# A change to a kernel

A Trainium2 kernel in raw Bass. Each change is traced through the code before it is run; then its result is given, and at the end why.

## The inputs

From the reference program:

~~~python
kernel_name = 'mk_adj_ffn_d4_adj_r2_bf01b6'
~~~

The reference program's inputs, by name, type and shape:

~~~text
x: float32 [64, 128, 128]
adj: int32 [64, 128, 128]
L0_gnn_Wq: float32 [128, 128]
L0_gnn_Wk: float32 [128, 128]
L0_gnn_Wv: float32 [128, 128]
L0_gnn_ln1_w: float32 [128]
L0_gnn_ln1_b: float32 [128]
L0_gnn_W1: float32 [128, 128]
L0_gnn_b1: float32 [128]
L0_gnn_ln2_w: float32 [128]
L0_gnn_ln2_b: float32 [128]
L0_gnn_W2: float32 [128, 128]
L0_gnn_b2: float32 [128]
L0_gnn_lnf_w: float32 [128]
L0_gnn_lnf_b: float32 [128]
L0_ffn_Wg: float32 [128, 8]
L0_ffn_bg: float32 [8]
L0_ffn_W1: float32 [8, 128, 512]
L0_ffn_b1: float32 [8, 512]
L0_ffn_W2: float32 [8, 512, 128]
L0_ffn_b2: float32 [8, 128]
L1_gnn_W_w: float32 [128, 128]
L1_gnn_W_b: float32 [128]
L1_gnn_Q_w: float32 [128, 128]
L1_gnn_Q_b: float32 [128]
L1_gnn_K_w: float32 [128, 128]
L1_gnn_K_b: float32 [128]
L1_ffn_gate_w: float32 [128, 8]
L1_ffn_gate_b: float32 [8]
L1_ffn_w1: float32 [8, 128, 512]
L1_ffn_b1: float32 [8, 512]
L1_ffn_w2: float32 [8, 512, 128]
L1_ffn_b2: float32 [8, 128]
L2_gnn_W: float32 [128, 128]
L2_gnn_a: float32 [256, 1]
L2_ffn_Wg: float32 [8, 128]
L2_ffn_bg: float32 [8]
L2_ffn_W1: float32 [8, 512, 128]
L2_ffn_b1: float32 [8, 512]
L2_ffn_W2: float32 [8, 128, 512]
L2_ffn_b2: float32 [8, 128]
L3_gnn_a0: float32 [128]
L3_gnn_a1: float32 [128]
L3_gnn_a2: float32 [128]
L3_gnn_a3: float32 [128]
L3_ffn_Wg: float32 [128, 8]
L3_ffn_bg: float32 [8]
L3_ffn_W1: float32 [8, 128, 256]
L3_ffn_b1: float32 [8, 256]
L3_ffn_W2: float32 [8, 256, 128]
L3_ffn_b2: float32 [8, 128]
~~~

## The kernel

This version passes the check below. Parts that the changes do not touch are left out, as marked.

~~~python
from contextlib import ExitStack
import numpy as np
import concourse.bass as bass
from concourse import mybir
from concourse.alu_op_type import AluOpType as ALU
F32 = mybir.dt.float32
BF16 = mybir.dt.bfloat16
I32 = mybir.dt.int32
U8 = mybir.dt.uint8
ACT = mybir.ActivationFunctionType
AX = mybir.AxisListType
P = 128
GRAPHS = 64
TOKENS = GRAPHS * P
GB = 4
BC = GB * P
U = 4
UG = U // 2
HG = UG * GB
GT = 2 * HG
LAYERS = 4
HALVES = GRAPHS // HG
E = 8
CAP = max(1, -(-5 * TOKENS // (4 * E)))
EPS = 1e-5
NEG_ADD = -1.0e9
NEG_HIDE = -1.0e30
BIGGEST = 3.0e38
FLT_MAX = float(np.finfo(np.float32).max)
LEAK = 0.2
NEG_BIG_RAW = -9.0e15 / LEAK
SCALE = float(P) ** -0.5
NEWTON = 0.703952253
NEWTON_ONE = 0.703952253 * 2.38924456
NEWTON_TWO = 1.5000003
MAGIC = float(0x5F1FFFF9 + 7 * (1 << 22))
IDS = 8
QUAD = 4
HID = [512, 512, 512, 256]
TOPK = [2, 1, 2, 2]
SIDE = [0, 0, 0, 1, 1, 1, 2, 2]
SIDES = max(SIDE) + 1
FIRST = [SIDE.index(s) for s in range(SIDES)]
LAST = [HALVES - 1 - SIDE[::-1].index(s) for s in range(SIDES)]
SIDE_TOKENS = [SIDE.count(s) * HG * P for s in range(SIDES)]
RS = max(SIDE_TOKENS) + P
XROWS = E * RS + E * P
TILES = [[-(-(n * k // P + E - 1) // IDS) * IDS for n in SIDE_TOKENS] for k in TOPK]
TMAX = max(max(t) for t in TILES)
JN = max(SIDE_TOKENS) // P
LAYER_TILES = [sum(t) for t in TILES]
C_ID, C_TRI, C_EBASE, C_PRIO, C_J, C_LE, C_T = np.cumsum([0, P, P, E, E, JN, E * E]).tolist()
C_N = C_T + TMAX
def constants():
    c = np.zeros((P, C_N), np.float32)
    p = np.arange(P)[:, None]
    c[:, C_ID:C_ID + P] = np.eye(P)
    c[:, C_TRI:C_TRI + P] = p < np.arange(P)[None, :]
    c[:, C_EBASE:C_EBASE + E] = np.arange(E) * RS
    c[:, C_PRIO:C_PRIO + E] = E - np.arange(E)
    c[:, C_J:C_J + JN] = np.arange(JN) * P
    c[:, C_LE:C_LE + E * E] = (np.arange(E)[None, :] <= np.arange(E)[:, None]).reshape(1, E * E)
    c[:, C_T:C_T + TMAX] = np.arange(TMAX)
    return c
class Sems:
    def __init__(self, nc):
        self.nc, self.by = nc, {}
    def __getitem__(self, name):
        if name not in self.by:
            self.by[name] = self.nc.alloc_semaphore(name)
        return self.by[name]
BLOCKS = GRAPHS // GB
STARTS = {
    "y_used": BLOCKS, "sr": BLOCKS, "k": BLOCKS, "k_ps": BLOCKS,
    "prod": 2 * BLOCKS, "kinds": 2 * BLOCKS,
    "s0": 3 * BLOCKS, "s1": 3 * BLOCKS, "s2": 3 * BLOCKS, "s3": 3 * BLOCKS, "filled": 3 * BLOCKS,
    "s0_ps": 3 * BLOCKS, "s1_ps": 3 * BLOCKS, "s2_ps": 3 * BLOCKS, "s3_ps": 3 * BLOCKS,
    "xa0": 3 * BLOCKS, "xa1": 3 * BLOCKS, "xa2": 3 * BLOCKS, "xa3": 3 * BLOCKS,
    "ln_in_shift": HALVES,
}
class Half:
    def __init__(self, h):
        self.h, self.k, self.n = h, h // HALVES, h % HALVES
        self.it, self.group = h // 2, h % 2
        self.us = range(self.group * UG, self.group * UG + UG)
        self.cols = slice(self.group * HG, (self.group + 1) * HG)
        self.graphs = slice(self.n * HG, (self.n + 1) * HG)
        self.block = {u: self.it * U + u + 1 for u in self.us}
        self.last = self.block[self.us[-1]]
        self.half = h + 1
        self.loaded = 16 * (self.it + 1)
        self.side = SIDE[self.n]
        self.old = h >= 2
    def dram(self, u):
        return self.n * UG + u % UG
class Woven:
    def __init__(self, *programs):
        self.programs = [[next(steps, None), n, steps] for n, steps in enumerate(programs)]
    def run(self):
        while True:
            left = [p for p in self.programs if p[0] is not None]
            if not left:
                return
            first = min(left, key=lambda p: p[:2])
            first[0] = next(first[2], None)
class Counter:
    def __init__(self):
        self.n = 0
    def up(self):
        self.n += 1
        return self.n
class Chain:
    def __init__(self, eng, sem):
        self.eng, self.sem, self.n = eng, sem, 0
    def done(self, ins):
        self.n += 1
        ins.then_inc(self.sem, 1)
        return self.n
    def wait(self, n):
        self.eng.wait_ge(self.sem, n)
def g4(ap):
    return ap.rearrange("p (g c) -> p g c", g=GB)
def wide(ap, n=P):
    return ap.unsqueeze(2).to_broadcast([ap.shape[0], ap.shape[1], n])
def rows(ap, n=GB):
    return ap.unsqueeze(1).to_broadcast([ap.shape[0], n, ap.shape[1]])
def sent(T, turns):
    return 16 * GB * (sum(TOPK[:T.k]) * (HALVES // 2) + TOPK[T.k] * turns)
def sends_landed(eng, S, T, u):
    if T.old:
        eng.wait_ge(S[f"sent{u}"], sent(T, T.n // 2))
def norm_dve(v, S, T, R, chain, start, end, x, eps, shifted, out, ready, B=None):
    B = B or R.B
    st = B.stats[:, T.cols, :]
    b = {n: B.small[n][:, T.cols] for n in B.small}
    step = (end - start) / 14
    time = Counter()
    def done(ins):
        n = chain.done(ins)
        yield start + step * time.up()
        chain.wait(n)
    for j, tile in enumerate(graphs_of(T, x)):
        if j == HG // 2:
            yield start + step * time.up()
        last = v.bn_stats(st[:, j, :], tile)
    yield from done(last)
    v.tensor_tensor(b["sum"], st[:, :, 1], st[:, :, 4], ALU.add)
    v.tensor_tensor(b["dif"], st[:, :, 1], st[:, :, 4], ALU.subtract)
    yield from done(v.tensor_tensor(b["cv"], st[:, :, 2], st[:, :, 5], ALU.add))
    yield from done(v.scalar_tensor_tensor(b["d2"], b["dif"], 0.25 * P, b["dif"], ALU.mult, ALU.mult))
    yield from done(v.scalar_tensor_tensor(b["ve"], b["d2"], P * eps, b["cv"], ALU.add, ALU.add))
    yield from done(v.tensor_scalar(b["y0"].bitcast(I32), b["ve"].bitcast(I32), -0.5, MAGIC, ALU.mult, ALU.add))
    yield from done(v.tensor_tensor(b["g"], b["y0"], b["y0"], ALU.mult))
    yield from done(v.scalar_tensor_tensor(b["r0"], b["g"], -NEWTON / P, b["ve"], ALU.mult, ALU.mult))
    yield from done(v.scalar_tensor_tensor(b["y1"], b["r0"], NEWTON_ONE, b["y0"], ALU.add, ALU.mult))
    yield from done(v.tensor_tensor(b["g"], b["y1"], b["y1"], ALU.mult))
    yield from done(v.scalar_tensor_tensor(b["r1"], b["g"], -0.5 / P, b["ve"], ALU.mult, ALU.mult))
    yield from done(v.scalar_tensor_tensor(b["rstd"], b["r1"], NEWTON_TWO, b["y1"], ALU.add, ALU.mult))
    v.scalar_tensor_tensor(b["shift"], b["sum"], -0.5, b["rstd"], ALU.mult, ALU.mult).then_inc(S[shifted], 1)
    yield start + step * time.up()
    v.wait_ge(S[shifted], T.half)
    u = T.us[0]
    if ready == "send_ready":
        sends_landed(v, S, T, u)
    for g in range(GB):
        c = slice(u * GB + g, u * GB + g + 1)
        last = v.tensor_scalar(out[u][:, g, :], x[u][:, g * P:(g + 1) * P], B.rstd[:, c], B.shift[:, c], ALU.mult, ALU.add)
    last.then_inc(S[ready + "_dve"], 1)
    yield end
def xn_of(R):
    return [g4(x) for x in R.xn]
def ln_apply_act(a, S, T, out, x, shifted, ready, B):
    a.wait_ge(S[shifted], T.half)
    u = T.us[-1]
    for g in range(GB):
        c, j = slice(g * P, (g + 1) * P), u * GB + g
        to = out[u][:, g, :] if len(out[u].shape) == 3 else out[u][:, c]
        last = a.activation(to, x[u][:, c], ACT.Identity, bias=B.shift[:, j:j + 1], scale=B.rstd[:, j:j + 1])
    last.then_inc(S[ready + "_act"], 1)
def either(S, T, name, u):
    return S[name + ("_dve" if u == T.us[0] else "_act")], T.half
def graphs_of(T, tiles):
    return [tiles[u][:, g * P:(g + 1) * P] for u in T.us for g in range(GB)]
class Views:
    pass
def route_transpose_pe(pe, S, T, R):
    if T.h:
        pe.wait_ge(S["ranks_read"], T.half - 1)
    if T.h + 1 < LAYERS * HALVES and (T.h + 1) // HALVES == 3:
        pe.wait_ge(S["s3"], T.last + UG)
    for u in T.us:
        pe.wait_ge(*either(S, T, "send_ready", u))
        for g in range(GB):
            last = pe.transpose(R.ps[u][:, g * P:(g + 1) * P], R.send[u][:, g, :], R.ident)
        last.then_inc(S["fT_ps"], 1)
def route_logits_pe(pe, S, T, R):
    for u in T.us:
        pe.wait_ge(S["fT"], T.block[u])
        for g in range(GB):
            last = pe.matmul(R.ps[u][:, g * E:(g + 1) * E], R.tT[u][:, g * P:(g + 1) * P], R.wg[T.k],
                             start=True, stop=True)
        last.then_inc(S["logit_ps"], 1)
def ranks(T, R):
    return R.ps[(T.us[0] + UG) % U][:, 0:HG * E]
def so_far(T, R):
    return R.ps[(T.us[0] + UG) % U][:, HG * E:HG * E + E]
def route_rank_pe(pe, S, T, R):
    if T.h + 1 < HALVES:
        pe.wait_ge(S["h3n_dve"], T.half + 1)
    elif T.h + 1 < LAYERS * HALVES:
        pe.wait_ge(S["mixed"], T.last + 1)
    pe.wait_ge(S["chosen"], T.half)
    rank, chosen, before = ranks(T, R), R.chosen[:, T.cols, :], R.before_b[T.group]
    pe.matmul(rank, R.tri_b, chosen.rearrange("p j e -> p (j e)"), start=True, stop=False)
    pe.matmul(rank.rearrange("p (j e) -> p j e", e=E), R.ones_b, rows(before, HG), start=False, stop=False)
    for j in range(HG - 1):
        last = pe.matmul(rank[:, (j + 1) * E:].rearrange("p (j e) -> p j e", e=E), R.ones_b,
                         rows(chosen[:, j, :], HG - 1 - j), start=False, stop=(j == HG - 2))
    if T.n in LAST:
        pe.matmul(so_far(T, R), R.ones_b, before, start=True, stop=False)
        for j in range(HG):
            last = pe.matmul(so_far(T, R), R.ones_b, chosen[:, j, :], start=False, stop=(j == HG - 1))
    last.then_inc(S["rank_ps"], 1)
def route_copies_act(a, S, T, R):
    for u in T.us:
        a.wait_ge(S["fT_ps"], T.block[u])
        a.activation(R.tT[u], R.ps[u], ACT.Copy).then_inc(S["fT"], 1)
def route_exp_act(a, S, T, R):
    if T.k == 3:
        return
    a.wait_ge(S["gap"], T.half)
    gap, ex = (R.gap[:, T.cols], R.ex[:, T.cols]) if TOPK[T.k] == 2 else (R.gap8[:, T.cols, :], R.ex8[:, T.cols, :])
    a.activation(ex, gap, ACT.Exp).then_inc(S["gap_exp"], 1)
def send_act(a, S, T, R, shifted):
    sends_landed(a, S, T, T.us[-1])
    ln_apply_act(a, S, T, [g4(x) for x in R.send_flat], R.xw, shifted, "send_ready", R.B)
def route_views(T, R):
    V = Views()
    c = T.cols
    V.logit, V.logit2, V.t8, V.slot8, V.gap8, V.ex8, V.chosen = (
        x[:, c, :] for x in (R.logit, R.logit2, R.t8, R.slot8, R.gap8, R.ex8, R.chosen))
    V.best, V.gap, V.ex, V.den = (x[:, c] for x in (R.best, R.gap, R.ex, R.den))
    V.top, V.pos = R.top[:, :, c], [R.choice[:, i, T.graphs, :] for i in range(2)]
    V.w, V.slot = R.w[:, :, T.graphs], R.slot[:, :, T.graphs]
    return V
def logits_read_pe(pe, S, T):
    if T.old:
        pe.wait_ge(S["logit"], T.last - U)
def route_logits_dve(v, S, T, R):
    for u in T.us:
        v.wait_ge(S["logit_ps"], T.block[u])
        v.tensor_tensor(R.logit[:, u * GB:(u + 1) * GB, :], R.ps[u][:, 0:GB * E].rearrange("p (g e) -> p g e", e=E),
                        rows(R.bg[T.k]), ALU.add).then_inc(S["logit"], 1)
def route_choose_dve(v, S, T, R, chain, start, end):
    two, V = TOPK[T.k] == 2, route_views(T, R)
    step = (end - start) / (12 if two else 6)
    time = Counter()
    def done(ins):
        n = chain.done(ins)
        yield start + step * time.up()
        chain.wait(n)
    v.wait_ge(S["logit"], T.last)
    for c in range(TOPK[T.k]):
        lg = V.logit if c == 0 else V.logit2
        yield from done(v.tensor_reduce(V.top[:, c, :], lg, axis=AX.X, op=ALU.max))
        yield from done(v.tensor_tensor(V.t8, lg, wide(V.top[:, c, :], E), ALU.is_equal))
        yield from done(v.tensor_tensor(V.t8, V.t8, rows(R.prio, HG), ALU.mult))
        yield from done(v.tensor_reduce(V.best, V.t8, axis=AX.X, op=ALU.max))
        yield from done(v.tensor_tensor(V.pos[c], V.t8, wide(V.best, E), ALU.is_equal))
        if c == 0 and two:
            yield from done(v.scalar_tensor_tensor(V.logit2, V.pos[0], -BIGGEST, V.logit, ALU.mult, ALU.add))
    if T.n == 0:
        R.before_at = chain.done(v.memset(R.before, 0.0))
    chain.wait(R.before_at)
    v.tensor_copy(R.before_b[T.group], R.before)
    if two:
        v.tensor_tensor(V.chosen, V.pos[0], V.pos[1], ALU.add).then_inc(S["chosen"], 1)
    else:
        v.tensor_copy(V.chosen, V.pos[0]).then_inc(S["chosen"], 1)
    if two and T.k != 3:
        v.tensor_tensor(V.gap, V.top[:, 1, :], V.top[:, 0, :], ALU.subtract).then_inc(S["gap"], 1)
    if not two:
        v.tensor_tensor(V.gap8, V.logit, wide(V.top[:, 0, :], E), ALU.subtract).then_inc(S["gap"], 1)
    v.wait_ge(S["chosen"], T.half)
    yield from done(v.tensor_reduce(R.turn_count, V.chosen.rearrange("p j e -> p e j"), axis=AX.X, op=ALU.add))
    R.before_at = chain.done(v.tensor_tensor(R.before, R.before, R.turn_count, ALU.add))
def rank_dve(v, S, T, R):
    V = route_views(T, R)
    v.wait_ge(S["rank_ps"], T.half)
    rank = ranks(T, R).rearrange("p (j e) -> p j e", e=E)
    if TOPK[T.k] == 1:
        v.scalar_tensor_tensor(V.t8, rank, float(CAP), V.pos[0], ALU.is_lt, ALU.mult)
    if T.n in LAST:
        R.total_at[T.side] = R.chains[T.k].done(v.tensor_copy(R.total[T.side], so_far(T, R)))
    if T.side:
        R.chains[T.k].wait(R.base_at[T.side])
    v.tensor_tensor(V.slot8, rank, rows(R.ebase[T.side], HG), ALU.add).then_inc(S["ranks_read"], 1)
def route_rows_dve(v, S, T, R, chain, start, end):
    two, V = TOPK[T.k] == 2, route_views(T, R)
    step = (end - start) / (5 if two else 6)
    time = Counter()
    def done(ins):
        n = chain.done(ins)
        yield start + step * time.up()
        chain.wait(n)
    if T.k != 3:
        v.wait_ge(S["gap_exp"], T.half)
    v.wait_ge(S["ranks_read"], T.half)
    if not two:
        v.tensor_reduce(V.best, V.t8, axis=AX.X, op=ALU.add)
        yield from done(v.tensor_reduce(V.den, V.ex8, axis=AX.X, op=ALU.add))
        yield from done(v.reciprocal(V.w[:, 0, :], V.den))
        yield from done(v.tensor_tensor(V.w[:, 0, :], V.w[:, 0, :], V.best, ALU.mult))
    elif T.k != 3:
        yield from done(v.tensor_scalar(V.den, V.ex, 1.0, None, ALU.add))
        yield from done(v.reciprocal(V.w[:, 0, :], V.den))
        v.tensor_tensor(V.w[:, 1, :], V.ex, V.w[:, 0, :], ALU.mult)
    if two:
        v.tensor_tensor(V.logit2, V.pos[1], V.slot8, ALU.mult)
    yield from done(v.tensor_tensor(V.logit, V.pos[0], V.slot8, ALU.mult))
    if two:
        v.tensor_reduce(V.den, V.logit2, axis=AX.X, op=ALU.add)
    yield from done(v.tensor_reduce(V.best, V.logit, axis=AX.X, op=ALU.add))
    if two:
        v.tensor_copy(V.slot[:, 1, :], V.den)
    v.tensor_copy(V.slot[:, 0, :], V.best).then_inc(S["routed"], 1)
def route_pool(g, S, T, R):
    g.wait_ge(S["routed"], T.half)
    for u in T.us:
        g.wait_ge(*either(S, T, "send_ready", u))
        for c in range(TOPK[T.k]):
            for j in range(GB):
                n = T.n * HG + (u - T.us[0]) * GB + j
                g.indirect_dma_start(R.xbuf[T.side], bass.IndirectOffsetOnAxis(ap=R.slot[:, c, n:n + 1], axis=0),
                                     R.send[u][:, j, :], None).then_inc(S[f"sent{u}"], 16)
def gather_pool(g, S, T, R):
    k = T.k - 1
    R.tiles.stored(g, S, k, T.side)
    g.wait_ge(S["placed"], k * SIDES + T.side + 1)
    for u in T.us:
        if T.old:
            g.wait_ge(S["y_used"], T.block[u] - U)
        y = R.yin[u][:, 0:GB * TOPK[k] * P].rearrange("p (g c d) -> p g c d", g=GB, c=TOPK[k])
        for j in range(GB):
            for c in range(TOPK[k]):
                n = T.n * HG + (u - T.us[0]) * GB + j
                g.indirect_dma_start(y[:, j, c, :], None, R.ybuf[k % 2][T.side][0:TILES[k][T.side] * P, :],
                                     bass.IndirectOffsetOnAxis(ap=R.slot_y[:, c, n:n + 1], axis=0)).then_inc(S[f"y{u}"], 16)
def gathered(eng, S, T, u):
    k = T.k - 1
    eng.wait_ge(S[f"y{u}"], 16 * GB * (sum(TOPK[:k]) * (HALVES // 2) + TOPK[k] * (T.n // 2 + 1)))
def block_rows(ap, block):
    return ap[block:block + 1, :, :].rearrange("b p c -> p (b c)")
WINDOWS = [[(5.35, 7.4), (8.3, 10.4), (10.42, 12.8)]] * 3 + [[(5.35, 7.45), (8.3, 9.8), (10.3, 12.0)]]
RELOAD = 12.85
FINISH = [(31.65, 32.0), (32.1, 32.9), (32.5, 33.0), (33.95, 34.25), (34.3, 34.6), (34.7, 35.0), (36.1, 36.4), (36.5, 36.8)]
def load_x(s, S, T, R):
    for u in T.us:
        if T.old and T.h - 2 < HALVES:
            s.wait_ge(S["xT_ps"], T.block[u] - U)
            s.wait_ge(S["xb"], T.block[u] - U)
        elif T.old:
            s.wait_ge(S["y_used"], T.block[u] - U)
        if T.k:
            s.wait_ge(S[f"stored{u}"], T.loaded - 16 * (HALVES // 2))
        s.dma_start(R.xin[u], block_rows(R.xres if T.k else R.x_dram, T.dram(u))).then_inc(S[f"x{u}"], 16)
def load_adj(s, S, T, R):
    for u in T.us:
        if T.old:
            s.wait_ge(S["adj_used"], T.block[u] - U)
        s.dma_start(R.adj[u], block_rows(R.adj_dram, T.dram(u))).then_inc(S[f"adj{u}"], 16)
def loads_sync(s, S, T, R):
    if T.k < LAYERS:
        yield T.h - 1.7
        load_x(s, S, T, R)
        yield T.h - 1.0
        load_adj(s, S, T, R)
    else:
        yield FINISH[T.n][0] - 0.05
        load_x(s, S, T, R)
def mask_pool(g, S, T, R, op):
    for u in T.us:
        g.wait_ge(S[f"adj{u}"], T.loaded)
        if T.old:
            g.wait_ge(S["s_ps"], T.block[u] - U)
        g.tensor_scalar(R.mask[u], R.adj[u], 0.0, None, op).then_inc(S["adj_used"], 1)
def residual_dve(v, S, T, R):
    k = T.k - 1
    for u in T.us:
        v.wait_ge(S[f"x{u}"], T.loaded)
        v.wait_ge(S[f"stored{u}"], T.loaded - 16)
    v.wait_ge(S["send_ready_act"], min(T.half - 2, LAYERS * HALVES))
    chain = R.chains[min(T.k, LAYERS - 1)]
    if TOPK[k] == 1:
        for u in T.us:
            chain.wait(R.finite_at[u])
            v.tensor_tensor(R.xw[u], R.xin[u], R.yin[u][:, 0:BC], ALU.add).then_inc(S["y_used"], 1)
    else:
        first = {}
        for c in range(2):
            for u in T.us:
                y = R.yin[u].rearrange("p (g c d) -> p g c d", g=GB, c=2)
                if c == 0:
                    gathered(v, S, T, u)
                else:
                    chain.wait(first[u])
                if k == 3:
                    last = v.tensor_tensor(g4(R.xw[u]), g4((R.xin, R.xw)[c][u]), y[:, :, c, :], ALU.add)
                else:
                    for g in range(GB):
                        n = T.n * HG + (u - T.us[0]) * GB + g
                        cs = slice(g * P, (g + 1) * P)
                        last = v.scalar_tensor_tensor(R.xw[u][:, cs], y[:, g, c, :], R.w[:, c, n:n + 1], (R.xin, R.xw)[c][u][:, cs],
                                                      ALU.mult, ALU.add)
                if c == 0:
                    first[u] = chain.done(last)
                else:
                    last.then_inc(S["y_used"], 1)
    v.wait_ge(S["y_used"], T.last)
def transpose_pe(pe, S, T, R, src, ready, out):
    for u in T.us:
        for r in ready:
            pe.wait_ge(S[r], T.block[u])
        for g in range(GB):
            last = pe.transpose(R.ps[u][:, g * P:(g + 1) * P], src[u][:, g * P:(g + 1) * P], R.ident)
        last.then_inc(S[out], 1)
def transpose_shared_pe(pe, S, T, R, src, ready, out):
    for u in T.us:
        pe.wait_ge(*either(S, T, ready, u))
        for g in range(GB):
            last = pe.transpose(R.ps[u][:, g * P:(g + 1) * P], src[u][:, g * P:(g + 1) * P], R.ident)
        last.then_inc(S[out], 1)
def matmul_wide(pe, S, T, R, w, rhs, ready, out):
    for u in T.us:
        for r in ready:
            pe.wait_ge(S[r], T.block[u])
        pe.matmul(R.ps[u], w, rhs[u], start=True, stop=True).then_inc(S[out], 1)
def matmul_graphs(pe, S, T, R, lhs, rhs, ready, out, row=None, bank=lambda u: u, hide=None):
    for u in T.us:
        ps = R.ps[bank(u)]
        for r in ready:
            pe.wait_ge(S[r], T.block[u])
        if row is not None:
            pe.matmul(g4(ps), R.ones_b[0:3, :], rows(row), start=True, stop=False)
        for g in range(GB):
            c = slice(g * P, (g + 1) * P)
            b = rhs[u][:, c] if isinstance(rhs, list) else rhs
            last = pe.matmul(ps[:, c], lhs[u][:, c], b, start=(row is None and (hide is None or g == 0)), stop=(hide is None and (row is None or g == GB - 1)))
        if hide is not None:
            pe.wait_ge(S["adj_used"], T.block[u])
            last = pe.matmul(ps, hide, R.mask[u], start=False, stop=True)
        last.then_inc(S[out], 1)
def evacuate_act(a, S, T, R, dst, ready, out, func=ACT.Copy, bias=0.0, scale=1.0):
    for u in T.us:
        a.wait_ge(S[ready], T.block[u])
        a.activation(dst[u], R.ps[u], func, bias=bias, scale=scale).then_inc(S[out], 1)
def maximum_dve(v, S, T, R, src, scored):
    for u in T.us:
        if scored == "leaky":
            R.chains[T.k].wait(R.leaky_at[u])
        else:
            v.wait_ge(S[scored], T.block[u])
        at = R.chains[T.k].done(v.tensor_reduce(R.mx[:, u * GB:(u + 1) * GB], g4(src[u]), axis=AX.X, op=ALU.max))
    R.chains[T.k].wait(at)
    v.tensor_scalar(R.nmx[:, T.cols], R.mx[:, T.cols], -1.0, None, ALU.mult).then_inc(S["nmx"], 1)
def softmax_act(a, S, T, R, src):
    a.wait_ge(S["nmx"], T.half)
    for u in T.us:
        for g in range(GB):
            c = u * GB + g
            last = a.activation(R.pr[u][:, g * P:(g + 1) * P], src[u][:, g * P:(g + 1) * P], ACT.Exp,
                                bias=R.nmx[:, c:c + 1], accum_out=R.sm[:, c:c + 1])
        last.then_inc(S["pr"], 1)
def reciprocals_dve(v, S, T, R):
    v.wait_ge(S["pr"], T.last)
    v.reciprocal(R.rs[:, T.cols], R.sm[:, T.cols]).then_inc(S["rs"], 1)
def finish_dve(v, S, T, R):
    for u in T.us:
        v.wait_ge(S["mixed"], T.block[u])
        v.tensor_tensor(R.xw[u], R.xw[u], R.sc[u], ALU.add).then_inc(S["xw_new"], 1)
    v.wait_ge(S["xw_new"], T.last)
def store_act(a, S, T, R, to):
    for u in T.us:
        a.wait_ge(S["xw_new"], T.block[u])
        a.dma_start(block_rows(to, T.dram(u)), R.xw[u]).then_inc(S[f"stored{u}"], 16)
def leaky_dve(v, S, T, R, raw):
    for u in T.us:
        v.wait_ge(S[raw], T.block[u])
        R.leaky_at[u] = R.chains[T.k].done(v.scalar_tensor_tensor(R.sc[u], R.sc[u], LEAK, R.sc[u], ALU.mult, ALU.max))
def plan_dve(v, S, R, T):
    k, side, n_tiles = T.k, T.side, TILES[T.k][T.side]
    chain = R.chains[k]
    at = T.h + 2.6
    time = Counter()
    def done(ins):
        n = chain.done(ins)
        yield at + 0.02 * time.up()
        chain.wait(n)
    yield at
    if k:
        R.tiles.stored(v, S, k - 1, side)
    chain.wait(R.total_at[side])
    n8, t8, end8, to_y = R.plan_n, R.plan_t, R.plan_end, R.plan_y
    if side + 1 < SIDES:
        R.base_at[side + 1] = chain.done(v.tensor_tensor(R.ebase[side + 1], R.ebase[0], R.total[side], ALU.subtract))
    if side:
        yield from done(v.tensor_tensor(n8, R.total[side], R.total[side - 1], ALU.subtract))
    else:
        yield from done(v.tensor_copy(n8, R.total[0]))
    v.tensor_tensor(R.tab_pad[side], n8[0:1, :], R.ebase[0][0:1, :], ALU.add).then_inc(S["pad_table"], 1)
    j = R.const[:, C_J:C_J + JN]
    big = R.wide_a[:, 0:E * JN].rearrange("p (e j) -> p e j", e=E)
    yield from done(v.tensor_tensor(big, rows(j, E), wide(n8, JN), ALU.is_lt))
    yield from done(v.tensor_reduce(t8, big, axis=AX.X, op=ALU.add))
    upto = R.wide_a[:, 0:E * E].rearrange("p (e f) -> p e f", e=E)
    yield from done(v.tensor_tensor(upto, R.const[:, C_LE:C_LE + E * E].rearrange("p (e f) -> p e f", e=E), rows(t8, E), ALU.mult))
    yield from done(v.tensor_reduce(end8, upto, axis=AX.X, op=ALU.add))
    yield from done(v.tensor_tensor(to_y, end8, t8, ALU.subtract))
    to_y_at = chain.done(v.scalar_tensor_tensor(to_y, to_y, float(P), R.ebase[0], ALU.mult, ALU.subtract))
    past = R.wide_a[0:1, 0:n_tiles * E].rearrange("p (t e) -> p t e", e=E)
    skip = R.wide_b[0:1, 0:n_tiles * E].rearrange("p (t e) -> p t e", e=E)
    t_row = R.const[0:1, C_T:C_T + n_tiles]
    ex, st = R.plan_e[0:1, 0:n_tiles], R.plan_s[0:1, 0:n_tiles]
    yield from done(v.tensor_tensor(past, wide(t_row, E), rows(end8[0:1, :], n_tiles), ALU.is_ge))
    yield from done(v.tensor_tensor(skip, past, rows(t8[0:1, :], n_tiles), ALU.mult))
    v.tensor_reduce(ex, past, axis=AX.X, op=ALU.add)
    yield from done(v.tensor_reduce(st, skip, axis=AX.X, op=ALU.add))
    yield from done(v.tensor_tensor(st, t_row, st, ALU.subtract))
    yield from done(v.scalar_tensor_tensor(st, ex, float(RS // P), st, ALU.mult, ALU.add))
    yield from done(v.tensor_scalar(ex, ex, float(E - 1), None, ALU.min))
    v.tensor_scalar(R.tab_r[side][0:1, 0:n_tiles], st, float(P), None, ALU.mult)
    v.tensor_copy(R.tab_e[side][0:1, 0:n_tiles], ex).then_inc(S["table"], 1)
    yield T.h + 2.92
    n0, n1 = FIRST[side] * HG, (LAST[side] + 1) * HG
    chain.wait(to_y_at)
    v.wait_ge(S["routed"], T.half)
    for c in range(TOPK[k]):
        away = R.wide_c[:, c, 0:(n1 - n0) * E].rearrange("p (j e) -> p j e", e=E)
        at = chain.done(v.tensor_tensor(away, R.choice[:, c, n0:n1, :], rows(to_y, n1 - n0), ALU.mult))
    yield T.h + 2.94
    chain.wait(at)
    for c in range(TOPK[k]):
        away = R.wide_c[:, c, 0:(n1 - n0) * E].rearrange("p (j e) -> p j e", e=E)
        at = chain.done(v.tensor_reduce(R.away[:, c, n0:n1], away, axis=AX.X, op=ALU.add))
    yield T.h + 2.96
    chain.wait(at)
    for c in range(TOPK[k]):
        last = v.tensor_tensor(R.slot_y[:, c, n0:n1], R.slot[:, c, n0:n1], R.away[:, c, n0:n1], ALU.add)
    last.then_inc(S["placed"], 1)
def plan_sync(s, S, R, T):
    yield T.h + 2.9
    no = T.k * SIDES + T.side + 1
    s.wait_ge(S["pad_table"], no)
    r = R.nc.values_load_multi_w_load_instructions(
        R.tab_pad[T.side], engines=[s.engine], min_val=0, max_val=XROWS - P,
        skip_runtime_bounds_check_because="a side has no more rows than an expert's part of the buffer holds")[1]
    for e in range(E):
        s.dma_start(R.xbuf[T.side][bass.ds(r[e], P), :], R.pad).then_inc(S["padded"], 16)
class Stream:
    def __init__(self, k, side, t0):
        self.k, self.side, self.no = k, side, k * SIDES + side + 1
        self.n = TILES[k][side]
        self.t0, self.q0 = t0, t0 // QUAD
        self.tiles, self.quads = range(t0, t0 + self.n), range(self.q0, self.q0 + self.n // QUAD)
        self.qn = self.quads[-1] + 1
        self.start, self.end = (HALVES * k + at for at in WINDOWS[k][side])
        self.H, self.NC = HID[k], HID[k] // P
        self.WC = self.H + self.NC * P
        self.WB = self.WC + self.NC
    def due(self, n):
        return self.start + 0.01 + (self.end - self.start - 0.04) * (n - self.t0) / self.n
class Tiles:
    def __init__(self, R):
        self.R, self.streams, t0 = R, [], 0
        self.nth, seen = {}, [0] * QUAD
        for k in range(LAYERS):
            for side in range(SIDES):
                X = Stream(k, side, t0)
                self.streams.append(X)
                t0 += X.n
                for q in X.quads:
                    seen[q % 4] += 16 * QUAD
                    self.nth[q] = seen[q % 4]
    def stream(self, k, side):
        return self.streams[k * SIDES + side]
    def rows_landed(self, eng, S, q):
        eng.wait_ge(S[f"rows{q % 4}"], self.nth[q])
    def y_stored(self, eng, S, q):
        eng.wait_ge(S[f"yst{q % 4}"], self.nth[q] // QUAD)
    def stored(self, eng, S, k, side):
        for q in self.stream(k, side).quads[-4:]:
            self.y_stored(eng, S, q)
    def table(self, eng, S, X):
        eng.wait_ge(S["table"], X.no)
        eng.wait_ge(S["walls"], 16 * R_WALLS * (X.k + 1))
    def ids(self, eng, X, n):
        at = n - X.t0
        return self.R.nc.values_load_multi_w_load_instructions(
            self.R.tab_e[X.side][0:1, at:at + IDS], engines=[eng.engine], min_val=0, max_val=E - 1,
            skip_runtime_bounds_check_because="the plan's table is clipped to the experts")[1]
    def rows_of(self, eng, X, q):
        at = (q - X.q0) * QUAD
        return self.R.nc.values_load_multi_w_load_instructions(
            self.R.tab_r[X.side][0:1, at:at + QUAD], engines=[eng.engine], min_val=0, max_val=XROWS - P,
            skip_runtime_bounds_check_because="a tile's first row lies in an expert's part of the buffer or in the idle rows")[1]
    def run_pe(self, pe, S):
        R, X = self.R, self.R.X
        def transpose(q, free):
            self.rows_landed(pe, S, q)
            if free > 0:
                pe.wait_ge(S["y"], free)
            for i in range(QUAD):
                last = pe.transpose(X.xy[(q + 1) % 2][:, i * P:(i + 1) * P], X.row[q % 4][:, i, :], R.ident)
            last.then_inc(S["rT_ps"], 1)
        def up(Y, n):
            q, t = n // QUAD, n % QUAD * P
            if n % QUAD == 0:
                pe.wait_ge(S["rT"], q + 1)
            pe.wait_ge(S["w"], n + 1)
            for c in range(Y.NC):
                cs = slice(c * P, (c + 1) * P)
                last = pe.matmul(X.hid[n % 2][:, cs], X.w[n % 3][:, cs], X.xT[q % 2][:, t:t + P], start=True, stop=True)
            last.then_inc(S["h_ps"], 1)
# ... lines 624 to 652 left out
    def run_act(self, a, S):
        R, X = self.R, self.R.X
        def rT(q):
            a.wait_ge(S["rT_ps"], q + 1)
            a.activation(X.xT[q % 2], X.xy[(q + 1) % 2], ACT.Copy).then_inc(S["rT"], 1)
        def hidden(Y, n, e):
            func = (ACT.Gelu, ACT.Relu, ACT.Relu, ACT.Gelu)[Y.k]
            a.wait_ge(S["h_ps"], n + 1)
            for c in range(Y.NC):
                cs = slice(c * P, (c + 1) * P)
                last = a.activation(X.hT[n % 2][:, cs], X.hid[n % 2][:, cs], func,
                                    bias=R.wall[:, bass.ds(e * Y.WB + (Y.WC + c), 1)])
            last.then_inc(S["h"], 1)
# ... lines 666 to 680 left out
    def run_dve(self, v, S):
        R, X = self.R, self.R.X
        def weights(Y, n, e):
            if n >= 3:
                v.wait_ge(S["h_ps"], n - 2)
            v.tensor_copy(X.w[n % 3][:, 0:Y.H], R.wall[:, bass.ds(e * Y.WB, Y.H)]).then_inc(S["w"], 1)
        def result(Y, q, e):
            v.wait_ge(S["y_ps"], q + 1)
            if q >= 2:
                self.y_stored(v, S, q - 2)
            for i in range(QUAD):
                last = v.tensor_tensor(X.y[q % 2][:, i, :], X.xy[q % 2][:, i * P:(i + 1) * P],
                                       R.b2[:, bass.ds(e[(QUAD * q + i) % IDS] * P, P)], ALU.add)
            last.then_inc(S["y"], 1)
# ... lines 695 to 712 left out
    def run_sync(self, s, S):
        R, X = self.R, self.R.X
        def load(Y, q):
            r = self.rows_of(s, Y, q)
            if q >= 4:
                s.wait_ge(S["rT_ps"], q - 3)
            for i in range(QUAD):
                s.dma_start(X.row[q % 4][:, i, :], R.xbuf[Y.side][bass.ds(r[i], P), :]).then_inc(S[f"rows{q % 4}"], 16)
        def store(Y, q):
            s.wait_ge(S["y"], q + 1)
            to = R.ybuf[Y.k % 2][Y.side][(q - Y.q0) * QUAD * P:(q - Y.q0 + 1) * QUAD * P, :]
            s.dma_start(to.rearrange("(i p) d -> p i d", p=P), X.y[q % 2]).then_inc(S[f"yst{q % 4}"], 16)
        for Y in self.streams:
            yield Y.start - 0.1
            s.wait_ge(S["table"], Y.no)
            last = HALVES * Y.k + LAST[Y.side]
            s.wait_ge(S["padded"], 16 * E * Y.no)
            for h in (last - 1, last):
                T = Half(h)
# ... lines 732 to 743 left out
class Mix:
    def __init__(self, R, S, T):
        self.R, self.S, self.T = R, S, T
    def lead(self, eng):
        pass
    def sync(self, s):
        return loads_sync(s, self.S, self.T, self.R)
    def norm(self, v, start, end, x, eps, shifted, out, ready, B=None):
        T, R = self.T, self.R
        return norm_dve(v, self.S, T, R, R.chains[T.k], T.h + start, T.h + end, x, eps, shifted, out, ready, B)
    def send(self, v, start, end):
        return self.norm(v, start, end, self.R.xw, EPS, "ln_send_shift", [x for x in self.R.send], "send_ready")
    def logits_dve(self, v, at):
        yield self.T.h + at
        route_logits_dve(v, self.S, self.T, self.R)
    def choose(self, v, start, end):
        T, R = self.T, self.R
        yield T.h + start
        yield from route_choose_dve(v, self.S, T, R, R.chains[T.k], T.h + start, T.h + end)
    def routes(self, v, rank, start, end):
        T, R = self.T, self.R
        yield T.h + rank
        rank_dve(v, self.S, T, R)
        yield T.h + start
        yield from route_rows_dve(v, self.S, T, R, R.chains[T.k], T.h + start, T.h + end)
    def next_layer(self):
        return (self.T.h + 1) // HALVES
class Mix0(Mix):
    def pool(self, g):
        S, T, R = self.S, self.T, self.R
        W = R.W
# ... lines 775 to 777 left out
        for u in T.us:
            g.wait_ge(S[f"x{u}"], T.loaded)
            if T.old:
                g.wait_ge(S["send_ready" + ("_dve" if u == T.us[0] else "_act")], T.half - 2)
                g.wait_ge(S[f"stored{u}"], T.loaded - 16)
            g.tensor_tensor(g4(R.xw[u]), g4(R.xin[u]), rows(W.lnf_b), ALU.add).then_inc(S["xb"], 1)
# ... lines 784 to 793 left out
    def pe(self, pe):
        S, T, R = self.S, self.T, self.R
        W = R.W
# ... lines 797 to 823 left out
    def tanh(self, a, n, src):
        S, T, R = self.S, self.T, self.R
        for u in T.us:
            a.wait_ge(S[("h1", "h2_ps")[n - 1]], T.block[u])
            a.activation(R.pr[u], src[u], ACT.Tanh, scale=0.5).then_inc(S[f"th{n}"], 1)
    def act(self, a):
        S, T, R = self.S, self.T, self.R
# ... lines 831 to 864 left out
    def swish(self, v, n, src):
        S, T, R = self.S, self.T, self.R
        for u in T.us:
            v.wait_ge(S[f"th{n}"], T.block[u])
            at = R.chains[0].done(v.scalar_tensor_tensor(R.sc[u], R.pr[u], 1.0, src[u], ALU.add, ALU.mult))
        R.chains[0].wait(at)
    def dve(self, v):
        S, T, R = self.S, self.T, self.R
# ... lines 873 to 879 left out
        reciprocals_dve(v, S, T, R)
        v.wait_ge(S["rs"], T.half)
        for u in T.us:
            v.wait_ge(S["o_ps"], T.block[u])
# ... lines 884 to 901 left out
class LaterMix(Mix):
    MASK = ALU.is_equal
    def late(self):
        return 0.11 if self.next_layer() == 3 else 0.0
    def pool(self, g):
        S, T, R = self.S, self.T, self.R
        yield T.h - 0.65
        self.masks(g)
        yield T.h - 0.5
        gather_pool(g, S, T, R)
        yield T.h - 0.2
        self.cleaned(g)
        yield T.h + 2.82
        route_pool(g, S, T, R)
    def masks(self, g):
        mask_pool(g, self.S, self.T, self.R, self.MASK)
    def cleaned(self, g):
        pass
    def routes_pe(self, pe):
        S, T, R = self.S, self.T, self.R
        yield T.h + 1.82 + self.late()
        route_transpose_pe(pe, S, T, R)
        yield T.h + 1.88 + self.late()
        route_logits_pe(pe, S, T, R)
        yield T.h + 2.53
        route_rank_pe(pe, S, T, R)
    def sends_act(self, a):
        S, T, R = self.S, self.T, self.R
        yield T.h + 1.805
        send_act(a, S, T, R, "ln_send_shift")
        yield T.h + 1.86 + self.late()
        route_copies_act(a, S, T, R)
        yield T.h + 2.34
        route_exp_act(a, S, T, R)
    def tail_dve(self, v):
        yield from self.send(v, 1.57, 1.8)
        yield from self.logits_dve(v, 2.0)
        yield from self.choose(v, 2.07, 2.33)
        yield from self.routes(v, 2.55, 2.56, 2.78)
class Mix1(LaterMix):
    def pe(self, pe):
        S, T, R = self.S, self.T, self.R
        W = R.W
# ... lines 945 to 960 left out
    def act(self, a):
        S, T, R = self.S, self.T, self.R
        W = R.W
# ... lines 964 to 982 left out
    def dve(self, v):
        S, T, R = self.S, self.T, self.R
# ... lines 985 to 993 left out
        reciprocals_dve(v, S, T, R)
        v.wait_ge(S["rs"], T.half)
        for u in T.us:
            v.wait_ge(S["o_ps"], T.block[u])
# ... lines 998 to 1003 left out
class ScaledMix(LaterMix):
    FUNC = ACT.Copy
    def mixed_act(self, a):
        S, T, R = self.S, self.T, self.R
        a.wait_ge(S["rs"], T.half)
        for u in T.us:
            a.wait_ge(S["o_ps"], T.block[u])
            for g in range(GB):
                c = slice(g * P, (g + 1) * P)
                last = a.activation(R.sc[u][:, c], R.ps[u][:, c], self.FUNC, scale=R.rs[:, u * GB + g:u * GB + g + 1])
            last.then_inc(S["mixed"], 1)
class Mix2(ScaledMix):
    FUNC = ACT.Relu
    MASK = ALU.is_le
    def kinds(self, u):
        kinds = self.R.yin[u][:, BC:2 * BC].bitcast(U8)
        return [kinds[:, n * BC:(n + 1) * BC] for n in range(3)]
    def cleaned(self, g):
        S, T, R = self.S, self.T, self.R
        for u in T.us:
            gathered(g, S, T, u)
            n = T.n * HG + (u - T.us[0]) * GB
            y = g4(R.yin[u][:, 0:BC])
            g.tensor_tensor(y, y, wide(R.w[:, 0, n:n + GB]), ALU.mult).then_inc(S["prod"], 1)
        for u in T.us:
            y, (_, too_high, too_low) = R.yin[u][:, 0:BC], self.kinds(u)
            g.wait_ge(S["prod"], T.block[u])
            g.tensor_scalar(too_high, y, FLT_MAX, None, ALU.is_gt)
            g.tensor_scalar(too_low, y, -FLT_MAX, None, ALU.is_lt).then_inc(S["kinds"], 1)
    def finite(self, v):
        S, T, R = self.S, self.T, self.R
# ... lines 1035 to 1045 left out
    def pe(self, pe):
        S, T, R = self.S, self.T, self.R
        W = R.W
# ... lines 1049 to 1067 left out
    def act(self, a):
        S, T, R = self.S, self.T, self.R
# ... lines 1070 to 1086 left out
    def dve(self, v):
        S, T, R = self.S, self.T, self.R
# ... lines 1089 to 1104 left out
class Mix3(ScaledMix):
    def masks(self, g):
        pass
    def routes_pe(self, pe):
        S, T, R = self.S, self.T, self.R
        yield T.h + 1.94
        route_transpose_pe(pe, S, T, R)
        yield T.h + 1.98
        route_logits_pe(pe, S, T, R)
        yield T.h + 2.5
        route_rank_pe(pe, S, T, R)
    def late(self):
        return 0.1
    def scores(self, pe, n):
        S, T, R = self.S, self.T, self.R
        free = [f"s{n - 2}"] if n >= 2 else []
        matmul_graphs(pe, S, T, R, (R.q, R.k)[n % 2], R.tT, [f"xa{n}"] + free, f"s{n}_ps",
                      bank=lambda u: (u + n % 2 * UG) % U)
    def pe(self, pe):
        S, T, R = self.S, self.T, self.R
# ... lines 1125 to 1129 left out
        yield T.h + 0.58
        pe.wait_ge(S["ranks_read"], T.half - 2)
        pe.wait_ge(S["mixed"], T.block[T.us[0]] - 1)
        self.scores(pe, 1)
# ... lines 1134 to 1142 left out
    def weighted(self, a, n):
        S, T, R = self.S, self.T, self.R
        for u in T.us:
            a.wait_ge(S["xT"], T.block[u])
            if n >= 2:
                a.wait_ge(S[f"s{n - 2}_ps"], T.block[u])
            a.activation((R.q, R.k)[n % 2][u], R.tT[u], ACT.Copy, scale=R.W.a_k[:, n:n + 1]).then_inc(S[f"xa{n}"], 1)
    def act(self, a):
        S, T, R = self.S, self.T, self.R
# ... lines 1152 to 1172 left out
    def dve(self, v):
        S, T, R = self.S, self.T, self.R
        def pick(n):
            for u in T.us:
                v.wait_ge(S[f"s{n}_ps"], T.block[u])
                v.wait_ge(S[f"s{n - 1}" if n else "filled"], T.block[u])
                v.wait_ge(S["adj_used"], T.block[u])
                v.copy_predicated(R.sc[u], R.kind[u][n], R.ps[(u + n % 2 * UG) % U]).then_inc(S[f"s{n}"], 1)
# ... lines 1181 to 1207 left out
class Finish(Mix):
    def pool(self, g):
        yield FINISH[self.T.n][0]
        gather_pool(g, self.S, self.T, self.R)
    def pe(self, pe):
        return iter(())
    def dve(self, v):
        S, T, R = self.S, self.T, self.R
        yield FINISH[T.n][1]
        residual_dve(v, S, T, R)
    def act(self, a):
        S, T, R = self.S, self.T, self.R
        yield FINISH[T.n][1] + 0.05
        for u in T.us:
            a.wait_ge(S["y_used"], T.block[u])
            a.dma_start(block_rows(R.out_dram, T.dram(u)), R.xw[u]).then_inc(S[f"stored{u}"], 16)
MIXES = [Mix0, Mix1, Mix2, Mix3, Finish]
R_WALLS = 2 * E + 2
class Weights:
# ... lines 1227 to 1244 left out
    def load(self, s, S, k):
        D = self.D
        def vec(n):
            return D[n].rearrange("(p o) -> p o", o=1)
        def row(n, copies=P):
            return D[n].rearrange("(o p) -> o p", o=1).to_broadcast([copies, P])
# ... lines 1251 to 1262 left out
    def wait(self, eng, S, k):
        eng.wait_ge(S["later_weights" if k else "mix_weights"], 16 * (11 if k else 13))
    def load_experts(self, s, S, k):
        D, R = self.D, self.R
        if k:
            s.wait_ge(S["y"], R.tiles.stream(k - 1, SIDES - 1).qn)
        H = HID[k]
        NC = H // P
        WC = H + NC * P
        WB = WC + NC
# ... lines 1273 to 1279 left out
    def sync(self, s, S):
        D, R = self.D, self.R
# ... lines 1282 to 1284 left out
        yield -1.6
        for k in range(LAYERS):
            s.dma_start(R.wg[k], D[f"F{k}_wg"]).then_inc(S["gates"], 16)
            s.dma_start(R.bg[k], D[f"F{k}_bg"].rearrange("(o p) -> o p", o=1).to_broadcast([P, E])).then_inc(S["gates"], 16)
        yield 0.1
        for k in range(1, LAYERS):
            self.load(s, S, k)
        s.wait_ge(S["pad"], 1)
# ... lines 1293 to 1296 left out
        self.load_experts(s, S, 0)
        for k in range(1, LAYERS):
            yield HALVES * (k - 1) + RELOAD
            self.load_experts(s, S, k)
    def split_rows(self, v, S, step, rest, parts, part):
        R = self.R
# ... lines 1303 to 1313 left out
    def start_pe(self, pe, S):
        R = self.R
# ... lines 1316 to 1329 left out
        pe.wait_ge(S["bf"], 1)
        pe.wait_ge(S["gates"], 16 * 2 * LAYERS)
        yield 1.4
        self.wait(pe, S, 1)
# ... lines 1334 to 1351 left out
    def scratch(self, n):
        return self.R.X.y[0][:, n, :]
    def start_dve(self, v, S):
        R = self.R
# ... lines 1356 to 1382 left out
        v.sem_inc(S["bf"], 1)
        v.wait_ge(S["gates"], 16 * 2 * LAYERS)
        yield 1.5
        self.wait(v, S, 1)
# ... lines 1387 to 1406 left out
    def start_act(self, a, S):
        yield 4.0
        a.wait_ge(S["qb"], 2)
        a.wait_ge(S["wqk"], 4)
        self.wait(a, S, 3)
        a.wait_ge(S["constants"], 1)
    def start_pool(self, g, S):
        yield -3.0
        for name, n in STARTS.items():
            g.sem_inc(S[name], n)
        self.wait(g, S, 0)
def build(nc, D, x_dram, adj_dram, out_dram, phases=99):
    with ExitStack() as ctx:
        def sb(name, shape, dt=F32):
            return ctx.enter_context(nc.sbuf_tensor("sb_" + name, shape, dt))
        R = Views()
        R.nc = nc
        R.x_dram, R.adj_dram, R.out_dram = x_dram, adj_dram, out_dram
        def per_block(name, dt=F32, n=BC):
            t = sb(name, [P, U, n], dt)
            return [t[:, u, :] for u in range(U)]
# ... lines 1428 to 1442 left out
        R.hidden = R.hidden_col.to_broadcast([P, BC])
        gate = sb("gate", [P, LAYERS, 2, E])
        R.wg, R.bg = [gate[:, k, 0, :] for k in range(LAYERS)], [gate[:, k, 1, :] for k in range(LAYERS)]
        names = ["sum", "dif", "cv", "d2", "ve", "y0", "y1", "r0", "r1", "g", "rstd", "shift"]
        def norm_buffers(name):
            B = Views()
            B.stats = sb("stats" + name, [P, GT, 6])[:, :, :]
            ln = sb("ln" + name, [P, len(names), GT])
            B.small = {n: ln[:, i, :] for i, n in enumerate(names)}
            B.rstd, B.shift = B.small["rstd"], B.small["shift"]
            return B
# ... lines 1454 to 1464 left out
        R.before = sb("before", [P, E])[:, :]
# ... lines 1466 to 1470 left out
        def sides(name, n, dt=F32):
            return [sb(f"{name}{side}", [1, n], dt)[:, :] for side in range(SIDES)]
# ... lines 1473 to 1477 left out
        X = R.X = Views()
        def ring(name, n, shape, dt=F32):
            return [sb(f"{name}{i}", [P] + shape, dt) for i in range(n)]
# ... lines 1481 to 1484 left out
        R.ps = [ctx.enter_context(nc.psum_tensor(f"ps{u}", [P, BC], F32))[:, :] for u in range(U)]
        X.hid = [ctx.enter_context(nc.psum_tensor(f"hid{i}", [P, BC], F32))[:, :] for i in range(2)]
        X.xy = [ctx.enter_context(nc.psum_tensor(f"xy{i}", [P, BC], F32))[:, :] for i in range(2)]
        R.xbuf = [nc.dram_tensor(f"routed_rows{side}", (XROWS, P), F32, kind="Internal").ap() for side in range(SIDES)]
        R.ybuf = [[nc.dram_tensor(f"expert_rows{n}{side}", (TMAX * P, P), F32, kind="Internal").ap() for side in range(SIDES)] for n in range(2)]
        R.xres = nc.dram_tensor("residual", (GRAPHS // GB, P, BC), F32, kind="Internal").ap()
        W = R.W = Weights(nc, sb, R, D)
        R.tiles = Tiles(R)
        R.total_at, R.base_at, R.leaky_at, R.finite_at = {}, {}, {}, {}
        S = Sems(nc)
        halves = [MIXES[h // HALVES](R, S, Half(h)) for h in range((LAYERS + 1) * HALVES)]
        lasts = [Half(HALVES * k + n) for k in range(LAYERS) for n in LAST]
        with nc.Block() as block:
            @block.sync
            def _(s):
                Woven(W.sync(s, S), *[m.sync(s) for m in halves], *[plan_sync(s, S, R, T) for T in lasts], R.tiles.run_sync(s, S)).run()
            @block.gpsimd
            def _(g):
                Woven(W.start_pool(g, S), *[m.pool(g) for m in halves]).run()
            @block.tensor
            def _(pe):
                Woven(W.start_pe(pe, S), *[m.pe(pe) for m in halves], R.tiles.run_pe(pe, S)).run()
            @block.scalar
            def _(a):
                Woven(W.start_act(a, S), *[m.act(a) for m in halves], R.tiles.run_act(a, S)).run()
                for u in range(U):
                    a.wait_ge(S[f"stored{u}"], 16 * (LAYERS + 1) * HALVES // 2)
            @block.vector
            def _(v):
                R.chains = [Chain(v, S[f"step{k}"]) for k in range(LAYERS)]
                Woven(W.start_dve(v, S), *[m.dve(v) for m in halves], *[plan_dve(v, S, R, T) for T in lasts], R.tiles.run_dve(v, S)).run()
def _blocks(a):
    return a.reshape(GRAPHS // GB, GB, P, -1).transpose(0, 2, 1, 3).reshape(GRAPHS // GB, P, -1)
# ... lines 1518 to 1540 left out
def kernel(**inputs):
    import concourse.bacc as bacc
    from concourse.bass_utils import run_bass_kernel_spmd
    nc = bacc.Bacc("TRN2", target_bir_lowering=False, num_devices=1)
    arrays = _arrays({n: np.asarray(a) for n, a in inputs.items()})
    D = {n: nc.dram_tensor(n, a.shape, mybir.dt.from_np(a.dtype), kind="ExternalInput").ap() for n, a in arrays.items()}
    out = nc.dram_tensor("out", (GRAPHS // GB, P, BC), F32, kind="ExternalOutput").ap()
    build(nc, D, D["x"], D["adj"], out)
    r = run_bass_kernel_spmd(nc, [arrays], core_ids=[0])
    return r.results[0]["out"].reshape(GRAPHS // GB, P, GB, P).transpose(0, 2, 1, 3).reshape(GRAPHS, P, P)
~~~

## The check

Each version is built for the chip and then run in the instruction-level simulator with its race detector on. The run must end, and the outputs must be finite and agree with the reference within bounds. A version can fail by a data race, a semaphore race, a deadlock, NaN or inf, wrong values, a read of memory that it has not written, or a refusal by the build. The simulator fills memory that was never written with NaN and refuses most reads of bytes that still belong to an earlier tile. The race detector takes semaphore waits and drains, with what follows from them, as order. Queue order serves between TensorE's matmuls and transposes, except in the row-tile case below; on another engine it does not order a compute instruction's write after an earlier compute instruction's read, whatever the distance. It also counts as data races, when nothing orders them, two engines on one PSUM bank and 32-partition quadrant, reads included; two matmuls from different row tiles of one tiling mode into one bank and quadrant; and two Pool instructions in which different Q7 cores both read or both write the same 16 partitions, the cores being counted from each operand's start partition. A wait on an engine's compute instruction covers its earlier compute instructions. Most reads of SBUF or PSUM bytes last written under another tensor's name are refused, padding included.

## Change 1, to the kernel above

~~~diff
--- before.py
+++ after.py
@@ -38,7 +38,7 @@
 QUAD = 4
 HID = [512, 512, 512, 256]
 TOPK = [2, 1, 2, 2]
-SIDE = [0, 0, 0, 1, 1, 1, 2, 2]
+SIDE = [0, 0, 1, 1, 1, 2, 2, 2]
 SIDES = max(SIDE) + 1
 FIRST = [SIDE.index(s) for s in range(SIDES)]
 LAST = [HALVES - 1 - SIDE[::-1].index(s) for s in range(SIDES)]
@@ -351,9 +351,9 @@
     eng.wait_ge(S[f"y{u}"], 16 * GB * (sum(TOPK[:k]) * (HALVES // 2) + TOPK[k] * (T.n // 2 + 1)))
 def block_rows(ap, block):
     return ap[block:block + 1, :, :].rearrange("b p c -> p (b c)")
-WINDOWS = [[(5.35, 7.4), (8.3, 10.4), (10.42, 12.8)]] * 3 + [[(5.35, 7.45), (8.3, 9.8), (10.3, 12.0)]]
-RELOAD = 12.85
-FINISH = [(31.65, 32.0), (32.1, 32.9), (32.5, 33.0), (33.95, 34.25), (34.3, 34.6), (34.7, 35.0), (36.1, 36.4), (36.5, 36.8)]
+WINDOWS = [[(4.35, 6.9), (7.35, 9.4), (10.35, 12.4)]] + [[(4.85, 6.9), (7.35, 9.4), (10.35, 12.4)]] * 2 + [[(4.85, 6.9), (7.35, 9.2), (10.3, 12.2)]]
+RELOAD = 12.45
+FINISH = [(31.65, 32.0), (32.1, 32.9), (33.3, 33.6), (33.95, 34.25), (34.3, 34.6), (36.3, 36.6), (36.65, 36.95), (37.0, 37.3)]
 def load_x(s, S, T, R):
     for u in T.us:
         if T.old and T.h - 2 < HALVES:
@@ -390,6 +390,7 @@
         v.wait_ge(S[f"x{u}"], T.loaded)
         v.wait_ge(S[f"stored{u}"], T.loaded - 16)
     v.wait_ge(S["send_ready_act"], min(T.half - 2, LAYERS * HALVES))
+    v.wait_ge(S["send_ready_dve"], min(T.half - 2, LAYERS * HALVES))
     chain = R.chains[min(T.k, LAYERS - 1)]
     if TOPK[k] == 1:
         for u in T.us:
~~~

### Trace

1. Hunks, in order.
- `SIDE` becomes [0,0,1,1,1,2,2,2]. It alters `FIRST`, `LAST`, `SIDE_TOKENS`, `TILES`, and each half's `xbuf`, `ybuf`, `ebase` and table.
- `WINDOWS`, `RELOAD` and `FINISH` change queue emission times on all engines.
- `residual_dve` gains `v.wait_ge(S["send_ready_dve"], min(T.half - 2, LAYERS * HALVES))`.

2. Shapes. HG = 8, so a half has 1024 tokens. `SIDE_TOKENS` = [2048, 3072, 3072], previously [3072, 3072, 2048]. RS = 3200, JN = 24 and XROWS are unchanged. `TILES` is [40, 56, 56] for k = 2 and [24, 32, 32] for k = 1; TMAX stays 56. `FIRST` = [0, 2, 5], `LAST` = [1, 4, 7]. No buffer grows.

3. Do the streams keep their alignment? t0 runs 0, 40, 96, 152, 176, 208, 240: all multiples of IDS = 8, so `e[(QUAD * q + i) % IDS]` matches `ids`. `nth` is accumulated per quad in global order, so no semaphore constant is stale.

4. Do idle tiles stay in bounds? Side 0, k = 2 uses at least 32 of 40 tiles, leaving at most 8 idle, at 8*RS + 0..7 tiles. E*P rows are exactly 8 tiles. With 3072 tokens, 48 of 56 gives 8 again. A pad starts at most at row 3072 within an expert's part and fits RS = 3200.

5. Rank bases. `so_far` is now computed for n = 1, 4, 7, whose groups are 1, 0, 1. It sits at columns 64..71 of the bank that holds the ranks. `rank_dve` copies it before the instruction that increments `ranks_read`, and `route_transpose_pe` waits on `ranks_read`, closing bank reuse. `base_at[1]` is set by the plan at 1 + 2.6 = 3.6; half 2 reads it at 4.51. `base_at[2]` is set at 6.6, read at 7.51. `total_at` is set at h + 2.51 in layer 0 and at h + 2.55 in the later layers, before the plan.

6. Can a stream be emitted before its inputs? Layer 0 side 0: plan 3.6 to 3.96, `route_pool` for h = 1 at 3.63, `plan_sync` 3.9, sync starts at 4.25. Side 1: h = 4, route 6.63, placed 6.96, stream 7.35. Side 2: h = 7, route 9.63, placed 9.96, sync 10.25. Later layers repeat with 12.75 after 11.96. None is early.

7. Do gathers sit after the stream? For layer k+1, n = 0 gathers at 7.5 after 6.9; n = 2 at 9.5 after 9.4; n = 5 at 12.5 after 12.4. The tight one is Pool at 17.5 (h = 18), waiting on stores of layer 1 side 1, ending at 17.4; the Pool route for h = 15 at 17.82 is first needed by the stream starting at 18.35. No cycle follows. Some `run_*` lines are left out, so the exact store lag is not visible; `due` ends 0.03 before the window end.

8. Reload: 12.45 follows the stream end 12.4 by 0.05, as 12.85 followed 12.8, and precedes the next sync start at 12.75. `s.wait_ge(S["y"], ...qn)` guards the old weights, and `table` waits for `walls`.

9. Reuse of `xbuf`: layer 1 routes into side 1 from h = 10 at 12.82, after Pool's own `stored` wait for side 1 at 9.5. `slot_y` of side 1 is rewritten at h = 12 + 2.96, after the residuals of halves 10 to 12 consumed their gathers.

10. Finish. Streams end at 30.9, 33.2 and 36.2. Gathers are at 31.65, 32.1 (side 0), 33.3, 33.95, 34.3 (side 1), 36.3, 36.65, 37.0 (side 2). Loads come 0.05 earlier and need `y_used` two halves back: n = 2 at 33.25 needs n = 0 at 32.0; n = 5 at 36.25 needs n = 3 at 34.25. Route for h = 31 at 33.82 precedes the sync wait at 34.2.

11. Can the added wait hang? `norm_dve` increments `send_ready_dve` once per half. n = 0 needs 31, issued at 31.8, before 32.0; n = 1 needs 32, issued at 32.8, before 32.9; later ones cap at 32. For the layers, h needs half h-1, whose send ends at h - 0.2 (h - 0.14 for h = 8 and 9); the act wait already needs that half's shift, emitted at about h - 0.216. The `dve` start times are left out. The wait orders the overwrite of `xw` after DVE's own reads.

12. Startup: `scratch` uses `X.y[0]`, and layer 0's stream now starts at 4.35 instead of 5.35. `start_act` at 4.0 waits on `qb` and `wqk`, suggesting preparation is over by then; the deciding `start_dve` and `start_pe` lines are left out.

13. Forecast: no fault is shown. The riskiest new access is the finishing write of `xw`, closed by the two `send_ready` waits and the `stored` wait; the residual doubt is the earlier first stream and the left-out lags. A pass is expected.

Verdict before the run: it passes the check (chance of passing: 77 in 100).

### Result

The version passed the check. It also gave the right result on a Trainium2 chip.

## Why change 1 passed

A near version failed with a data race:

~~~text
RaceCondition: Single-core race (core 0)
WRITE(sb_xw) without proper synchronization with prior op READ(sb_xw) which is DVE instruction #5001, but this WRITE is only synchronized with DVE instructions through #4996.
Prior Instruction I-65748 : DVE TensorScalarPtr wait:S[sent2]>=1664 out=[dt.float32@sb_send_set+1024:[[2048, 128], [1, 128]]] in=[dt.float32@sb_xw_set+1024:[[2048, 128], [1, 128]], dt.float32@sb_ln_set+168:[[192, 128], [1, 1]], dt.float32@sb_ln_set+184:[[192, 128], [1, 1]]] op0=AluOpType.mult reverse0=False op1=AluOpType.add reverse1=False apply_transpose=False is_tensor_scalar_addr=False is_scalar_tensor_tensor=False is_tensor_tensor_scan=False negate_second_output=False 
[cut]
~~~

From that version to this one:

~~~diff
--- before.py
+++ after.py
@@ -391,4 +391,5 @@
         v.wait_ge(S[f"stored{u}"], T.loaded - 16)
     v.wait_ge(S["send_ready_act"], min(T.half - 2, LAYERS * HALVES))
+    v.wait_ge(S["send_ready_dve"], min(T.half - 2, LAYERS * HALVES))
     chain = R.chains[min(T.k, LAYERS - 1)]
     if TOPK[k] == 1:
~~~

The riskiest place is `residual_dve` overwriting `R.xw[u]` while the sends of the half that last used this block group still read it. `norm_dve` reads `x[u]` on DVE for `T.us[0]`; `ln_apply_act` reads it on ScalarE for `T.us[-1]`. The old wait on `send_ready_act` covers the ScalarE reads. Through ScalarE's wait on `S[shifted]` it reaches back on DVE only to the shift, and the DVE apply instructions come after that.

The near version lacks only the `send_ready_dve` wait. Its message names the pair's earlier side: a DVE read of `sb_xw` at +1024 (u = 2, g = 0) with `S[sent2]>=1664`. From `sent`, 1664 = 64 × (5 × 4 + 2 × 3), so this is layer 3, n = 7, h = 31. The writer is likely the n = 1 Finish residual (h = 33), placed at 32.9 against the apply at about 32.784; the writer's id is cut.

For that half the new line waits for min(34 - 2, 32) = 32, which `last.then_inc(S[ready + "_dve"], 1)` reaches after the reads. The check's own rule decides: outside TensorE, queue order does not order a compute instruction's write after an earlier compute instruction's read.

The passing kernel had no such wait. Likely, DVE waits woven in between covered it there; those lines are partly left out.

The trace in hindsight. Step 11 decided it: "The wait orders the overwrite of `xw` after DVE's own reads" is the real reason, and step 13 names it as the riskiest access.

Step 11 is false in "that half's shift, emitted at about h - 0.216". For a half of layers 1 to 3, `norm_dve` emits the shift after 12 of the 14 steps that share 0.23, at about h - 0.233; the apply comes at h - 0.216. Likewise "issued at 31.8" and "issued at 32.8" should be about 31.784 and 32.784. The order before 32.0 and 32.9 still holds. Step 1 is too wide in "each half's": only the halves n = 2 and n = 5 of a layer change side.

The result settles the doubts of steps 7 and 12 for this version: the store lag and the first stream's earlier start. Both rested on left-out lines, and step 12 inferred from `start_act` that preparation was over.

To carry over. When a raw Bass schedule is retimed, check each overwrite against every engine that reads the buffer, the writer's own included: a wait that reaches back only to an instruction before the read does not cover it.
